# A change to a kernel

A Trainium2 kernel in raw Bass for eight cores. Each change is traced through the code before it is run; then its result is given, and at the end why.

## The inputs

From the reference program:

~~~python
kernel_name = 'mk_recurrent_d1_jaxref_2048_fd1d37'
def setup_inputs(seed: int = 0):
    np.random.seed(seed)
    _w = jnp.asarray
    def _L0_attn_setup():
        import jax, jax.numpy as jnp
        import numpy as np
        N_EMBD = 2048
        N_Q_HEAD = 16
        N_KV_HEADS = 4
        HEAD_SIZE = N_EMBD // N_Q_HEAD
        GROUP = N_Q_HEAD // N_KV_HEADS
        ROPE_BASE = 10000.0
        def apply_rope(x, seq_offset=0):
            B, H, T, D = x.shape
            half = D // 2
            inv_freq = 1.0 / ROPE_BASE ** (jnp.arange(0, half, dtype=jnp.float32) / half)
            pos = jnp.arange(seq_offset, seq_offset + T, dtype=jnp.float32)
            ang = pos[:, None] * inv_freq[None, :]
            cos = jnp.cos(ang)[None, None].astype(x.dtype)
            sin = jnp.sin(ang)[None, None].astype(x.dtype)
            x1, x2 = (x[..., :half], x[..., half:])
            return jnp.concatenate([x1 * cos - x2 * sin, x2 * cos + x1 * sin], axis=-1)
        key = jax.random.key(seed)
        k0, k1, k2, k3, k4 = jax.random.split(key, 5)
        B, T = (4, 2048)
        s = 1.0 / np.sqrt(N_EMBD)
        x = jax.random.normal(k0, (B, T, N_EMBD), dtype=jnp.float32)
        Wq = jax.random.normal(k1, (N_Q_HEAD * HEAD_SIZE, N_EMBD), dtype=jnp.float32) * s
        Wk = jax.random.normal(k2, (N_KV_HEADS * HEAD_SIZE, N_EMBD), dtype=jnp.float32) * s
        Wv = jax.random.normal(k3, (N_KV_HEADS * HEAD_SIZE, N_EMBD), dtype=jnp.float32) * s
        Wp = jax.random.normal(k4, (N_EMBD, N_Q_HEAD * HEAD_SIZE), dtype=jnp.float32) * s
        return {'x': x, 'Wq': Wq, 'Wk': Wk, 'Wv': Wv, 'Wp': Wp}
    _L0_attn_in = _L0_attn_setup()
    def _L0_ffn_setup():
        import jax, jax.numpy as jnp
        import numpy as np
        ZERO_POINT = 128.0
        def _dequant(wq, scale):
            return (wq.astype(jnp.float32) - ZERO_POINT) * scale[:, None]
        key = jax.random.key(seed)
        ks = jax.random.split(key, 7)
        H, I = (2048, 8192)
        B, S = (2, 2048)
        hidden_state = jax.random.normal(ks[0], (B, S, H), dtype=jnp.float32)
        gate_w = jax.random.randint(ks[1], (I, H), 0, 256, dtype=jnp.int32)
        up_w = jax.random.randint(ks[2], (I, H), 0, 256, dtype=jnp.int32)
        down_w = jax.random.randint(ks[3], (H, I), 0, 256, dtype=jnp.int32)
        gate_scale = jax.random.uniform(ks[4], (I,), dtype=jnp.float32) * 0.02
        up_scale = jax.random.uniform(ks[5], (I,), dtype=jnp.float32) * 0.02
        down_scale = jax.random.uniform(ks[6], (H,), dtype=jnp.float32) * 0.02
        return {'hidden_state': hidden_state, 'gate_w': gate_w, 'gate_scale': gate_scale, 'up_w': up_w, 'up_scale': up_scale, 'down_w': down_w, 'down_scale': down_scale}
    _L0_ffn_in = _L0_ffn_setup()
    _d = {
        "L0_attn_x": _L0_attn_in["x"],
        "L0_attn_Wq": _L0_attn_in["Wq"],
        "L0_attn_Wk": _L0_attn_in["Wk"],
        "L0_attn_Wv": _L0_attn_in["Wv"],
        "L0_attn_Wp": _L0_attn_in["Wp"],
        "L0_ffn_gate_w": _L0_ffn_in["gate_w"],
        "L0_ffn_gate_scale": _L0_ffn_in["gate_scale"],
        "L0_ffn_up_w": _L0_ffn_in["up_w"],
        "L0_ffn_up_scale": _L0_ffn_in["up_scale"],
        "L0_ffn_down_w": _L0_ffn_in["down_w"],
        "L0_ffn_down_scale": _L0_ffn_in["down_scale"],
    }
    _x0 = _d["L0_attn_x"]
    _d["L0_attn_x"] = jax.random.normal(jax.random.fold_in(jax.random.key(seed), 1), (8, 2048, 2048), dtype=_x0.dtype)
    del _x0
    return _d
~~~

## The kernel

This version passes the check below. Parts that the changes do not touch are left out, as marked.

~~~python
import numpy as np
from contextlib import ExitStack
import concourse.bass as bass
import concourse.mybir as mybir
from concourse.bass_utils import run_bass_kernel_spmd
from concourse.alu_op_type import AluOpType as OP
F32 = mybir.dt.float32
BF16 = mybir.dt.bfloat16
I32 = mybir.dt.int32
AF = mybir.ActivationFunctionType
AX = mybir.AxisListType.X
T = 2048
CD = 2048
FI = 8192
NT = 16
NCC = 16
NIC = 64
NU = 256
NP = NU // 2
SC = float(1.0 / np.sqrt(128.0))
KB = 1024
SEM_NAMES = (
    ["cst", "msk", "tab", "a_st", "a_mv", "a_sd", "a_rc", "a_mb", "a_xn", "a_tp", "a_ev",
     "kv_mm", "rp", "v_ev", "q_mm", "wv_ld", "prep", "t_sum", "kt_ld", "v_ld",
# ... lines 25 to 31 stand in the diff
    + [f"wq_ld{r}" for r in range(2)] + [f"w_ld{r}" for r in range(2)]
    + [f"qp_ld{r}" for r in range(2)] + [f"y_st{r}" for r in range(2)]
# ... lines 34 to 41 stand in the diff
    return g, tt, h4, 128 * (tt + 1)
def chunks(u):
    s = unit(u)[3]
# ... lines 45 to 50 left out
NS = 128
F16 = mybir.dt.float16
YORD = [0, 1, 2, 3]
CJOBS = ([(cb, jc) for cb in range(4) for jc in YORD[0:2]]
         + [(cb, jc) for jc in YORD[2:4] for cb in range(4)]
         + [(cb, jc) for cq in range(1, 4) for jc in YORD for cb in range(4 * cq, 4 * cq + 4)])
CBANK = [5, 7, 6, 0, 1, 2, 3, 4]
def y_last(jc):
    return max(p for p in range(NP) if unit(2 * p)[1] // 4 == jc)
def step(n):
    return n // 4, n // 2, n % 2, n % 4 >= 2
def early(n):
    return [] if n in (32, 64, 96) else [2 * n]
def late(n):
# ... lines 65 to 70 stand in the diff
    S = {n: es.enter_context(nc.semaphore(n)) for n in SEM_NAMES}
    def din(name, shape, dt):
        return nc.dram_tensor(name, shape, dt, kind="ExternalInput").ap()
    x_d = din("x", [T, CD], F32)
    xT_d = din("xT", [CD, T], F32)
# ... lines 76 to 81 left out
    dw_d = din("dw", [32, 128, 4096], I32)
# ... lines 83 to 85 left out
    cos_d = din("cost", [128, T], F32)
    sin_d = din("sint", [128, T], F32)
    idn_d = din("idn", [128, 128], BF16)
# ... lines 89 to 100 stand in the diff
    idh = small("idh_s", 128, F16)
    msk = small("msk_s", 128, BF16)
    gs_c = small("gs_c", 64)
# ... lines 104 to 109 stand in the diff
    rc = [small(f"rc{r}", 1) for r in range(4)]
    mb = [small(f"mb{r}", 1) for r in range(4)]
    nm2 = [small(f"nm2_{r}", 2) for r in range(4)]
    nm = [small(f"nm{r}", 1) for r in range(4)]
    ls2 = [small(f"ls2_{r}", 2) for r in range(4)]
    ls = [small(f"ls{r}", 1) for r in range(4)]
    rl = [small(f"rl{r}", 1) for r in range(4)]
    def at(name, kb, cols, dt):
        with ExitStack() as tmp:
            if kb:
                tmp.enter_context(nc.sbuf_tensor(f"pad_{name}", [128, int(kb * KB)],
                                                 mybir.dt.uint8))
            return tmp.enter_context(nc.sbuf_tensor(name, [128, cols], dt))
    def bank(name, b, n, dt=F32):
        with ExitStack() as tmp:
            if b:
                tmp.enter_context(nc.psum_tensor(f"pad_{name}", [128, 512 * b], F32))
            return tmp.enter_context(
                nc.psum_tensor(name, [128, (512 if dt == F32 else 1024) * n], dt))
# ... lines 129 to 151 left out
    ga = [at(f"ga{r}", 144 + 2 * r, 512, F32) for r in range(8)]
    KT = at("KT", 176, T, BF16)
    V = at("V", 180, NT * 128, BF16)
    s1 = [at(f"s1_{r}", 184 + 2 * r, 512, F32) for r in range(2)]
    s5 = at("s5", 188, 512, F32)
    rr = at("rr", 190, 512, F32)
    qq = at("qq", 192, 512, F32)
    hs = [at(f"hs{r}", (194, 195, 196, 197, 200, 202, 203, 204)[r], 512, BF16) for r in range(8)]
    qp = [at(f"qp{r}", 198 + r, 512, BF16) for r in range(2)]
    ys = [at(f"ys{r}", 201 + 0.5 * r, 256, BF16) for r in range(2)]
    wp = [at(f"wp{r}", (160, 164, 168, 172, 144, 148, 152, 156)[r], 2048, BF16)
# ... lines 163 to 174 stand in the diff
    o_ps = bank("o_ps", 4, 1)
    X_ps = bank("X_ps", 5, 1)
# ... lines 177 to 184 stand in the diff
        return YC[jc][:, hd * 512:hd * 512 + 512]
    def sync_program(e):
        for tt in range(NT):
# ... lines 188 to 193 left out
        for q in range(64):
            h, jc = q // 4, q % 4
            e.wait_ge(S["rp"], 4 * (16 + q + 1))
            e.dma_start(q_scr[h // 4, :, 4 * jc:4 * jc + 4, h % 4, :],
                        qst[jc][:].rearrange("p (a t) -> p a t", a=4)
                        ).then_inc(S[f"q_st{jc}"], 16)
# ... lines 200 to 207 left out
        for n in range(NS):
# ... lines 209 to 214 left out
            if n in (32, 64, 96):
                load_kt(e, n // 32)
# ... lines 217 to 232 stand in the diff
        store_y(e, NS - 1)
# ... lines 234 to 269 stand in the diff
            e.wait_ge(S["s_mm"], CH0[4 * (b - 1)])
        if b == 0:
# ... lines 272 to 283 left out
    def transpose_p(e, u):
        g, tt, h4, s = unit(u)
# ... lines 286 to 291 left out
                :, 0:tt + 1, (u % 2) * 128:(u % 2) * 128 + 128],
            E[u % 2][:, 0:s]).then_inc(S[f"tr{u % 4}"], 16)
# ... lines 294 to 326 stand in the diff
            e.wait_ge(S[f"xld{t}"], 16)
            e.dma_start(wk[j][:], wk_d[j]).then_inc(S[f"wk_ld{j}"], 16)
# ... lines 329 to 339 left out
        for n in range(NS):
# ... lines 341 to 353 left out
            e.tensor_tensor(qq[:], qq[:], s5[:], OP.add).then_inc(S["c22"], 1)
# ... lines 355 to 357 left out
        e.wait_ge(S["hh"], 4 * 64)
        e.wait_ge(S["c_mm"], 8)
# ... lines 360 to 379 stand in the diff
        e.dma_start(wq[h % 2][:], wq_d[h]).then_inc(S[f"wq_ld{h % 2}"], 16)
    def load_wp(e, cb):
        e.dma_start(wp[cb % 8][:], wp_d[cb]).then_inc(S[f"wp_ld{cb % 8}"], 16)
    def load_w(e, mt):
        e.dma_start(raw[mt % 2][:], (uw_d if mt % 2 else gw_d)[mt // 2]
                    ).then_inc(S[f"w_ld{mt % 2}"], 16)
    def t_sum(e, i, dst, x, y):
        if i > 1:
            e.wait_ge(S["t_sum"], i - 1)
        e.tensor_tensor(dst, x, y, OP.subtract).then_inc(S["t_sum"], 1)
# ... lines 390 to 409 left out
    def ln_tail(e, tt):
# ... lines 411 to 415 left out
        e.scalar_tensor_tensor(mb[tt % 4][:], mv[tt % 4][:, 0:1], -1.0, rc[tt % 4][:],
                               OP.mult, OP.mult).then_inc(S["a_mb"], 1)
    def rope(e, i, ps, jc, dst, scale):
        a, b = t1[i % 2], t2[i % 2]
        c0, c1 = jc * 512, jc * 512 + 512
        e.wait_ge(S[f"cos_ld{jc}"], 32)
        if i >= 2:
            e.wait_ge(S["rp"], 4 * (i - 1))
        e.scalar_tensor_tensor(a[:], ps[:], scale, cos_b[:, c0:c1], OP.mult, OP.mult
                               ).then_inc(S["rp"], 1)
        e.scalar_tensor_tensor(b[0:64, :], ps[64:128, :], scale, sin_b[64:128, c0:c1],
                               OP.mult, OP.mult).then_inc(S["rp"], 1)
        e.scalar_tensor_tensor(b[64:128, :], ps[0:64, :], scale, sin_b[0:64, c0:c1],
                               OP.mult, OP.mult).then_inc(S["rp"], 1)
        e.wait_ge(S["rp"], 4 * i + 3)
        e.tensor_tensor(dst, a[:], b[:], OP.add).then_inc(S["rp"], 1)
    def w_sub(e, mt):
        e.wait_ge(S[f"w_ld{mt % 2}"], 16 * (mt // 2 + 1))
        e.tensor_scalar(raw[mt % 2][:], raw[mt % 2][:], -128.0, None, OP.add
                        ).then_inc(S["w_sub"], 1)
    def w_sums(e, mt, first):
        w, z = raw[mt % 2], ws[mt % 2]
        a11, a12, a21, a22 = (w[:, i * 1024:i * 1024 + 1024] for i in range(4))
        z1, z2, z3, z4 = (z[:, i * 1024:i * 1024 + 1024] for i in range(4))
        e.wait_ge(S["w_sub"], mt + 1)
        if first:
            if mt >= 2:
                e.wait_ge(S["p3"], 2 * (mt - 1))
            e.tensor_tensor(z1, a21, a22, OP.add).then_inc(S["w_sum"], 1)
            e.wait_ge(S["w_sum"], 4 * mt + 1)
            e.tensor_tensor(z2, z1, a11, OP.subtract).then_inc(S["w_sum"], 1)
        else:
            e.tensor_tensor(z3, a11, a21, OP.subtract).then_inc(S["w_sum"], 1)
            e.wait_ge(S["w_sum"], 4 * mt + 2)
            e.tensor_tensor(z4, a12, z2, OP.subtract).then_inc(S["w_sum"], 1)
    def row_max(e, u):
# ... lines 452 to 459 left out
        if len(ch) == 2:
            e.wait_ge(S["mx"], CH0[u + 1])
            e.tensor_tensor(nm[u % 4][:], nm2[u % 4][:, 0:1], nm2[u % 4][:, 1:2],
                            OP.min).then_inc(S["nmin"], 1)
    def normalise(e, u):
        ch, s = chunks(u), unit(u)[3]
        e.wait_ge(S["ex"], CH0[u + 1])
        if len(ch) == 2:
            e.tensor_tensor(ls[u % 4][:], ls2[u % 4][:, 0:1], ls2[u % 4][:, 1:2],
                            OP.add).then_inc(S["lsum"], 1)
# ... lines 470 to 474 left out
        e.tensor_scalar(E[u % 2][:, 0:s], E[u % 2][:, 0:s], rl[u % 4][:], None,
                        OP.mult).then_inc(S["nrm"], 1)
    def h_part(e, n, i, src):
        k2, mt, half, up = step(n)
# ... lines 479 to 491 stand in the diff
            ln_tail(e, tt)
        for c in range(4):
# ... lines 494 to 522 left out
        for n in range(NS):
            k2, mt, half, up = step(n)
# ... lines 525 to 529 left out
            e.tensor_tensor(rr[:], Y_ps[:], s1[n % 2][:], OP.add).then_inc(S["r"], 1)
# ... lines 531 to 538 left out
            e.tensor_tensor(qq[:], Y_ps[:], s1[n % 2][:], OP.add).then_inc(S["q"], 1)
# ... lines 540 to 548 left out
            e.tensor_tensor(rr[:], Z_ps[:], rr[:], OP.add).then_inc(S["c12"], 1)
# ... lines 550 to 553 left out
            e.tensor_tensor(s1[n % 2][:], Y_ps[:], s1[n % 2][:], OP.add
                            ).then_inc(S["c21"], 1)
            if up:
                e.wait_ge(S["c12"], n + 1)
                h_part(e, n, 2, rr)
            if more:
                if half:
# ... lines 561 to 603 stand in the diff
            e.wait_ge(S["a_rc"], tt - 3)
        e.activation(sd[tt % 4][:], mv[tt % 4][:, 1:2], AF.Sqrt, bias=eps_c[:], scale=1.0
                     ).then_inc(S["a_sd"], 1)
    def ln_apply(e, tt):
# ... lines 608 to 610 left out
        e.activation(xnb[tt % 2][:], xr[tt % 4][:], AF.Identity, bias=mb[tt % 4][:],
                     scale=rc[tt % 4][:]).then_inc(S["a_xn"], 1)
    def xnT_evict(e, tt):
        e.wait_ge(S["a_tp"], tt + 1)
        e.activation(XC[tt // 4][:].rearrange("p (c t) -> p c t", c=NCC)[
                         :, :, (tt % 4) * 128:(tt % 4 + 1) * 128],
                     tp[tt % 2][:].rearrange("p (c t) -> p c t", c=NCC),
                     AF.Identity).then_inc(S["a_ev"], 1)
    def v_evict(e, tt):
# ... lines 620 to 623 left out
        e.activation(vst[i][:], jb[i][:], AF.Identity).then_inc(S["v_ev"], 1)
    def kv_store(e, c, i):
        e.wait_ge(S["rp"], 4 * (4 * c + i + 1))
# ... lines 627 to 637 left out
    def y_evict(e, p):
# ... lines 639 to 641 left out
        e.activation(ys[p % 2][:], o_ps[:, 0:256], AF.Identity).then_inc(S["y_ev"], 1)
    def exps(e, u):
# ... lines 644 to 652 left out
        for i, (a, b) in enumerate(ch):
            e.activation(E[u % 2][:, a:b], sc[(CH0[u] + i) % 2][:, 0:b - a], AF.Exp,
                         bias=nm[u % 4][:], accum_out=ls2[u % 4][:, i:i + 1]
                         ).then_inc(S["ex"], 1)
    def gate_part(e, n, i, src):
        k2, mt, half, up = step(n)
        if k2 >= 1:
            e.wait_ge(S["hh"], 4 * (2 * (k2 - 1) + half) + i + 1)
        k = 2 * k2 + h_place(i)[0]
        e.activation(ga[4 * half + i][:], src[:], AF.Silu, scale=gs_c[:, k:k + 1]
                     ).then_inc(S["ga"], 1)
    def scalar_program(e):
        e.dma_start(idh[:], idh_d).then_inc(S["cst"], 16)
        cos_load(e, 0)
        e.dma_start(gs_c[:], gs_d).then_inc(S["tab"], 16)
        e.dma_start(us_c[:], us_d).then_inc(S["tab"], 16)
# ... lines 669 to 675 stand in the diff
            if tt >= 1:
                xnT_evict(e, tt - 1)
# ... lines 678 to 680 left out
        for c in range(4):
            t0 = 4 * c + 4
            if t0 < NT:
                ln_sqrt(e, t0 + 1)
                xnT_evict(e, t0)
# ... lines 686 to 708 left out
        for n in range(NS):
            k2, mt, half, up = step(n)
# ... lines 711 to 713 left out
            e.activation(s1[n % 2][:], X_ps[:], AF.Identity).then_inc(S["s1"], 1)
# ... lines 715 to 720 left out
            e.activation(s5[:], Z_ps[:], AF.Identity).then_inc(S["s5"], 1)
# ... lines 722 to 738 left out
            if not up:
                e.wait_ge(S["c21"], n + 1)
                gate_part(e, n, 3, s1[n % 2])
        exps(e, 2 * NS - 1)
        y_evict(e, NP - 1)
        for j, (cb, jc) in enumerate(CJOBS):
# ... lines 745 to 768 stand in the diff
            e.wait_ge(S["a_ev"], tt - 1)
        for cc in range(NCC):
# ... lines 771 to 773 left out
    def rows_job(e, dst, w, jc, done):
        for cc in range(NCC):
            i = e.matmul(dst[:], w[:, cc * 128:(cc + 1) * 128], xcol(cc, jc * 512, 512),
                         start=(cc == 0), stop=(cc == NCC - 1))
        i.then_inc(done, 1)
# ... lines 779 to 786 left out
    def v_job(e, c, i):
        tt = 4 * c + i
        if tt == 0:
            e.wait_ge(S["wv_ld"], 64)
        e.wait_ge(S["rp"], 4 * tt + 3)
# ... lines 792 to 795 left out
    def product(e, ps, w, blk, x, first, done):
# ... lines 797 to 800 left out
        i.then_inc(done, 1)
    def scores(e, u):
        g, tt, h4, s = unit(u)
# ... lines 804 to 808 left out
        for i, (a, b) in enumerate(chunks(u)):
# ... lines 810 to 812 left out
            for c0 in range(a, b, 512):
                c1 = min(c0 + 512, b)
# ... lines 815 to 820 left out
    def pv(e, p):
        g, tt, h4, s = unit(2 * p)
# ... lines 823 to 834 left out
    def proj_job(e, j):
        cb, jc = CJOBS[j]
        e.wait_ge(S[f"wp_ld{cb % 8}"], 16 * (cb // 8 + 1))
        if cb == 0:
            e.wait_ge(S[f"yc_ld{jc}"], 16)
        if j >= 8:
            e.wait_ge(S["c_ev"], j - 7)
        elif j == 0:
            piece_read(e, NS - 1, 0)
        elif j == 1:
            e.wait_ge(S["c12"], NS)
        elif j == 2:
            e.wait_ge(S["c21"], NS)
        elif j <= 6:
            e.wait_ge(S["ex"], CH0[NU])
        else:
            e.wait_ge(S["y_ev"], NP)
        for hd in range(NCC):
# ... lines 853 to 866 stand in the diff
            x_transposes(e, tt)
        for c in range(4):
# ... lines 869 to 876 left out
        for q in range(64):
            h, jc = q // 4, q % 4
# ... lines 879 to 882 left out
            else:
                e.wait_ge(S["rp"], 4 * (16 + q - 4) + 3)
            rows_job(e, jb[q % 4], wq[h % 2], jc, S["q_mm"])
        e.wait_ge(S["rp"], 4 * 80)
        e.wait_ge(S["msk"], 32)
        for n in range(NS):
            k2, mt, half, up = step(n)
# ... lines 890 to 892 left out
            e.wait_ge(S["w_sub"], mt + 1)
# ... lines 894 to 896 left out
            e.wait_ge(S["w_sum"], 4 * mt + 2)
# ... lines 898 to 903 left out
            e.wait_ge(S["w_sum"], 4 * mt + 3)
# ... lines 905 to 908 left out
            e.wait_ge(S["w_sum"], 4 * mt + 4)
            e.wait_ge(S["s5"], n + 1)
            product(e, Z_ps, z, 3, x["B22"], False, S["p3"])
            e.wait_ge(S["q"], n + 1)
            product(e, Y_ps, w, 3, x["T4"], False, S["p4"])
# ... lines 914 to 916 left out
                scores(e, u)
        for j in range(64):
# ... lines 919 to 945 stand in the diff
            sync_program(e)
        @block.gpsimd
# ... lines 948 to 960 left out
def _consts():
# ... lines 962 to 968 left out
    idh = (ii == jj).astype(np.float16)
    msk = np.where(jj > ii, -1e30, 0.0).astype(ml_dtypes.bfloat16)
    return (np.ascontiguousarray(cos.astype(np.float32)),
            np.ascontiguousarray(sin.astype(np.float32)),
            np.ascontiguousarray(idn), np.ascontiguousarray(idh), np.ascontiguousarray(msk))
def _slabs(w, rows, dt):
    w = np.asarray(w, dt)
    o, i = w.shape
    w = w.reshape(o // rows, rows, i // 128, 128).transpose(0, 3, 2, 1)
    return np.ascontiguousarray(w).reshape(o // rows, 128, (i // 128) * rows)
# ... lines 979 to 987 stand in the diff
           L0_ffn_down_w, L0_ffn_down_scale):
    x = np.ascontiguousarray(np.asarray(L0_attn_x, dtype=np.float32))
    cosf, sinf, idn, idh, msk = _consts()
    common = {
        "wq": _slabs(L0_attn_Wq, 128, np.float32),
        "wk": _slabs(L0_attn_Wk, 128, np.float32),
        "wv": _slabs(L0_attn_Wv, 512, np.float32).reshape(128, 8192),
# ... lines 995 to 1001 stand in the diff
            np.asarray(L0_ffn_up_scale, np.float32).reshape(64, 128).T),
        "ds": np.ascontiguousarray(
            np.asarray(L0_ffn_down_scale, np.float32).reshape(16, 128).T),
        "cost": cosf, "sint": sinf, "idn": idn, "idh": idh, "msk": msk,
    }
    in_maps = [dict(common, x=np.ascontiguousarray(x[b]),
                    xT=np.ascontiguousarray(x[b].T)) for b in range(8)]
# ... lines 1009 to 1017 left out
~~~

## The check

Each version is built for the chip and then run in the instruction-level simulator with its race detector on. The run must end, and the outputs must be finite and agree with the reference within bounds. A version can fail by a data race, a semaphore race, a deadlock, NaN or inf, wrong values, a read of memory that it has not written, or a refusal by the build. The simulator fills memory that was never written with NaN and refuses most reads of bytes that still belong to an earlier tile.

## Change 1, to the kernel above

~~~diff
--- before.py
+++ after.py
@@ -25,7 +25,9 @@
      "p1", "p2", "p3", "p4", "p5", "p6", "p7", "w_sub", "w_sum",
      "s1", "s5", "r", "q", "c22", "c12", "c21", "ga", "hh",
      "s_mm", "pv_mm", "mx", "nmin", "ex", "lsum", "rcl", "nrm", "y_ev",
-     "c_mm", "c_ev", "d_mm", "d_grp", "d_sub", "e_g", "e_sg", "e_o"]
+     "h_t", "c_mm", "c_ev", "d_mm", "d_sub", "d_sum",
+     "d_y1", "d_xa", "d_x1", "d_z1", "d_y2", "d_x2", "d_z2", "d_y3",
+     "e_g", "e_sg", "e_o0", "e_o1"]
     + [f"xld{r}" for r in range(4)] + [f"wk_ld{r}" for r in range(4)]
     + [f"cos_ld{r}" for r in range(4)] + [f"q_st{r}" for r in range(4)]
     + [f"k_st{r}" for r in range(4)] + [f"v_st{r}" for r in range(4)]
@@ -34,8 +36,8 @@
     + [f"yc_ld{r}" for r in range(4)]
     + [f"tr{r}" for r in range(4)] + [f"h_st{r}" for r in range(8)]
     + [f"wp_ld{r}" for r in range(8)] + [f"s_st{r}" for r in range(4)]
-    + [f"hT_ld{r}" for r in range(8)] + [f"wd_ld{r}" for r in range(4)]
-    + [f"xs_ld{r}" for r in range(4)] + [f"o_st{r}" for r in range(4)]
+    + [f"tb_ld{r}" for r in range(11)] + [f"wd_ld{r}" for r in range(3)]
+    + [f"xs_ld{r}" for r in range(2)] + [f"o_st{r}" for r in range(4)]
 )
 def unit(u):
     g, tt, h4 = u // 64, (u % 64) // 4, u % 4
@@ -65,6 +67,19 @@
     return [2 * n, 2 * n + 1] if n in (32, 64, 96) else [2 * n + 1]
 def h_place(i):
     return ((0, 0), (1, 1), (0, 1), (1, 0))[i]
+ND = 64
+HBLK = {"T2": 0, "B11": 1, "T1": 2, "T3": 3, "B21": 4, "B22": 5, "T4": 6}
+HSLOT = {"B11": 0, "B22": 1, "B21": 3, "T1": 0, "T3": 2, "T2": 1, "T4": 3}
+NTB = 11
+def dstep(d):
+    return d // 32, (d // 8) % 4, d % 8
+PARTS = {d: [] for d in range(ND + 1)}
+for _i, _qs in enumerate([[0], [1], [2], [3], [4], [5], [6], [7, 8], [9, 10], [11, 12],
+                          [13, 14], [15]]):
+    PARTS[25 + _i] += [(0, _q) for _q in _qs]
+for _i, _qs in enumerate([[0, 1], [2], [3, 4], [5], [6, 7], [8], [9, 10],
+                          [11, 12, 13, 14, 15]]):
+    PARTS[57 + _i] += [(1, _q) for _q in _qs]
 def build_program():
     nc = bass.Bass("TRN2", target_bir_lowering=False)
     es = ExitStack()
@@ -89,12 +104,12 @@
     idh_d = din("idh", [128, 128], F16)
     msk_d = din("msk", [128, 128], BF16)
     out_d = nc.dram_tensor("out", [CD, T], F32, kind="ExternalOutput").ap()
-    h_scr = nc.dram_tensor("h_scr", [FI, T], BF16, kind="Internal").ap()
+    h_scr = nc.dram_tensor("h_scr", [2, 4, 7, 128, 4096], BF16, kind="Internal").ap()
     s_scr = nc.dram_tensor("s_scr", [CD, T], BF16, kind="Internal").ap()
     k_scr = nc.dram_tensor("k_scr", [4, 128, T], BF16, kind="Internal").ap()
     v_scr = nc.dram_tensor("v_scr", [4, 128, NT, 128], BF16, kind="Internal").ap()
     q_scr = nc.dram_tensor("q_scr", [4, 128, NT, 4, 128], BF16, kind="Internal").ap()
-    y_scr = nc.dram_tensor("y_scr", [4, 128, 16, 512], BF16, kind="Internal").ap()
+    y_scr = nc.dram_tensor("y_scr", [4, 16, 128, 512], BF16, kind="Internal").ap()
     def small(name, cols, dt=F32):
         return es.enter_context(nc.sbuf_tensor(name, [128, cols], dt))
     idn = small("idn_s", 128, BF16)
@@ -104,6 +119,7 @@
     us_c = small("us_c", 64)
     ds_c = small("ds_c", 16)
     eps_c = small("eps_c", 1)
+    zp_c = small("zp_c", 1)
     st = [small(f"st{r}", 24) for r in range(2)]
     mv = [small(f"mv{r}", 2) for r in range(4)]
     sd = [small(f"sd{r}", 1) for r in range(4)]
@@ -163,12 +179,14 @@
           for r in range(8)]
     sst = [at(f"sst{r}", 184 + r, 512, BF16) for r in range(4)]
     YC = [at(f"YC{c}", (64, 80, 32, 96)[YORD.index(c)], 8192, BF16) for c in range(4)]
-    hT = at("hT", 0, NIC * 1024, BF16)
-    wd = [at(f"wd{r}", (128, 140, 148, 156)[r], 4096, BF16) for r in range(4)]
-    xs = [at(f"xs{r}", 164 + 4 * r, 1024, F32) for r in range(4)]
-    sv = [at(f"sv{r}", 180 + 2 * r, 1024, BF16) for r in range(4)]
-    gg = [at(f"gg{r}", 188 + 2 * r, 512, F32) for r in range(4)]
-    oo = [at(f"oo{r}", 196 + 2 * r, 512, F32) for r in range(4)]
+    TR = [at(f"TR{r}", (0, 8, 16, 24, 48, 56, 112, 120, 196, 32, 40)[r], 4096, BF16)
+          for r in range(NTB)]
+    wd = [at(f"wd{r}", (128, 176, 160)[r], 4096, F16) for r in range(3)]
+    wz = [at(f"wz{r}", (136, 168)[r], 4096, F16) for r in range(2)]
+    acc = [at(f"acc{r}", 64 + 4 * r if r < 12 else 144 + 4 * (r - 12), 1024, F32)
+           for r in range(16)]
+    sv = [at(f"sv{r}", 184 + 2 * r, 1024, BF16) for r in range(2)]
+    xs = [at(f"xs{r}", 188 + 4 * r, 1024, F32) for r in range(2)]
     tp = [bank(f"tp{r}", 2 * r, 2, F16) for r in range(2)]
     jb = [bank(f"jb{r}", 4 + r, 1) for r in range(4)]
     sc = [bank(f"sc{r}", 2 * r, 2) for r in range(2)]
@@ -177,8 +195,9 @@
     Y_ps = bank("Y_ps", 6, 1)
     Z_ps = bank("Z_ps", 7, 1)
     c_ps = [bank(f"c_ps{r}", r, 1) for r in range(8)]
-    d_ps = [bank(f"d_ps{r}", r, 1) for r in range(8)]
-    hT3 = hT[:].rearrange("p (i t) -> p i t", i=NIC)
+    DY = [bank(f"DY{r}", (5, 0)[r], 1) for r in range(2)]
+    DX = [bank(f"DX{r}", (7, 1)[r], 1) for r in range(2)]
+    DZ = [bank(f"DZ{r}", (6, 2)[r], 1) for r in range(2)]
     def xcol(cc, t0, n):
         return XC[t0 // 512][:, cc * 512 + t0 % 512:cc * 512 + t0 % 512 + n]
     def y_col(hd, jc):
@@ -217,16 +236,19 @@
             if n >= 2:
                 store_y(e, n - 2)
             if n >= 1 and step(n - 1)[3]:
-                for i in range(4):
-                    store_h(e, n - 1, i)
+                for blk in ("B11", "B22", "B21"):
+                    store_h(e, n - 1, blk)
+            if n >= 5 and n % 4 in (1, 2):
+                for blk in ("T1", "T3", "T2", "T4"):
+                    store_h(e, n - 3, blk)
             if n in (32, 64, 96):
                 load_v(e, n // 32)
             if early(n):
                 transpose_p(e, 2 * n)
         transpose_p(e, 2 * NS - 1)
         store_y(e, NS - 2)
-        for i in range(4):
-            store_h(e, NS - 1, i)
+        for blk in ("B11", "B22", "B21"):
+            store_h(e, NS - 1, blk)
         e.wait_ge(S["p4"], NS)
         if y_last(YORD[2]) < NS - 1:
             load_yc(e, YORD[2])
@@ -234,36 +256,24 @@
         if y_last(YORD[2]) == NS - 1:
             load_yc(e, YORD[2])
         load_yc(e, YORD[3])
+        for n in (NS - 2, NS - 1):
+            for blk in ("T1", "T3", "T2", "T4"):
+                store_h(e, n, blk)
         for r in range(8):
-            e.wait_ge(S[f"h_st{r}"], 16 * 32)
+            e.wait_ge(S[f"h_st{r}"], 16 * (32 if r % 4 == 2 else 64))
         e.wait_ge(S["c_mm"], 16)
-        for ig in (0, 1, 3, 7):
-            load_hT(e, 0, ig)
-        e.wait_ge(S["c_mm"], 52)
-        load_hT(e, 0, 4)
-        e.wait_ge(S["c_mm"], 60)
-        load_hT(e, 0, 2)
-        load_hT(e, 0, 5)
+        for b in range(9):
+            load_tb(e, b)
         e.wait_ge(S["c_mm"], 64)
-        load_hT(e, 0, 6)
-        for r in range(4):
-            e.wait_ge(S[f"s_st{r}"], 16 * 16)
-        for n in range(8):
-            half, st4 = n // 4, n % 4
-            for hl in range(4):
-                hb = 4 * st4 + hl
-                if n > 0:
-                    e.wait_ge(S["e_o"], 8 * (n - 1) + 2 * hl + 2)
-                e.dma_start(xs[hl][:], xT_d[hb * 128:(hb + 1) * 128,
-                                            half * 1024:(half + 1) * 1024]
-                            ).then_inc(S[f"xs_ld{hl}"], 16)
-                e.dma_start(sv[hl][:], s_scr[hb * 128:(hb + 1) * 128,
-                                             half * 1024:(half + 1) * 1024]
-                            ).then_inc(S[f"xs_ld{hl}"], 16)
-            if n == 3:
-                for ig in range(8):
-                    piece_used(e, 24 + ig)
-                    load_hT(e, 1, ig)
+        for b in range(9, 56):
+            if b >= NTB:
+                ph, j = (b - NTB) // 7, (b - NTB) % 7
+                e.wait_ge(S["d_mm"], 7 * (8 * ph + 7) + j + 1)
+            load_tb(e, b)
+    def load_tb(e, b):
+        ph = b // 7
+        e.dma_start(TR[b % NTB][:], h_scr[ph // 4, ph % 4, b % 7]
+                    ).then_inc(S[f"tb_ld{b % NTB}"], 16)
     def load_qp(e, b):
         g, tt = b // 16, b % 16
         if b >= 2:
@@ -294,33 +304,26 @@
     def store_y(e, p):
         g, tt, h4, s = unit(2 * p)
         e.wait_ge(S["y_ev"], p + 1)
-        e.dma_start(y_scr[tt // 4, :, 4 * g + h4:4 * g + h4 + 2,
-                          (tt % 4) * 128:(tt % 4) * 128 + 128],
+        e.dma_start(y_scr[tt // 4, 4 * g + h4:4 * g + h4 + 2, :,
+                          (tt % 4) * 128:(tt % 4) * 128 + 128].rearrange("h p t -> p h t"),
                     ys[p % 2][:].rearrange("p (h t) -> p h t", h=2)
                     ).then_inc(S[f"y_st{p % 2}"], 16)
     def load_yc(e, jc):
         e.wait_ge(S["y_st0"], 16 * (y_last(jc) // 2 + 1))
         e.wait_ge(S["y_st1"], 16 * (y_last(jc) // 2 + 1))
-        e.dma_start(YC[jc][:], y_scr[jc].rearrange("p h t -> p (h t)")
+        e.dma_start(YC[jc][:].rearrange("p (h t) -> p h t", h=16),
+                    y_scr[jc].rearrange("h p t -> p h t")
                     ).then_inc(S[f"yc_ld{jc}"], 16)
-    def store_h(e, n, i):
+    def store_h(e, n, blk):
         k2, mt, half, up = step(n)
-        il, tl = h_place(i)
-        k, jc, b = 2 * k2 + il, 2 * half + tl, 2 * k2 + half
-        e.wait_ge(S["hh"], 4 * b + i + 1)
-        e.dma_start(h_scr[k * 128:(k + 1) * 128, jc * 512:(jc + 1) * 512],
+        b, i = 2 * k2 + half, HSLOT[blk]
+        if blk[0] == "B":
+            e.wait_ge(S["hh"], 4 * b + i + 1)
+        else:
+            e.wait_ge(S["h_t"], 4 * b + ("T1", "T3", "T2", "T4").index(blk) + 1)
+        kk = k2 % 8
+        e.dma_start(h_scr[half, k2 // 8, HBLK[blk], :, kk * 512:kk * 512 + 512],
                     hs[4 * half + i][:]).then_inc(S[f"h_st{4 * half + i}"], 16)
-    def piece_used(e, q):
-        n, ig = q // 8, q % 8
-        if ig < 7:
-            e.wait_ge(S["d_grp"], 7 * n + ig + 1)
-        else:
-            e.wait_ge(S["d_mm"], 8 * n + 8)
-    def load_hT(e, half, ig):
-        e.dma_start(hT3[:, 8 * ig:8 * ig + 8, :],
-                    h_scr[ig * 1024:(ig + 1) * 1024, half * 1024:(half + 1) * 1024]
-                    .rearrange("(i p) t -> p i t", p=128)
-                    ).then_inc(S[f"hT_ld{ig}"], 16)
     def gpsimd_program(e):
         for j in range(4):
             t = (1, 2, 3, 3)[j]
@@ -360,20 +363,54 @@
         for cb in range(4, 8):
             load_wp(e, cb)
         e.wait_ge(S["pv_mm"], NP)
-        e.dma_start(wd[0][:], dw_d[0]).then_inc(S["wd_ld0"], 16)
+        load_wd(e, 0)
         e.wait_ge(S["c_mm"], 16)
         for cb in range(8, 12):
             load_wp(e, cb)
+        load_wd(e, 1)
         e.wait_ge(S["c_mm"], 32)
         for cb in range(12, 16):
             load_wp(e, cb)
-        e.wait_ge(S["c_mm"], 64)
-        for q in range(1, 64):
-            if q >= 4:
-                piece_used(e, q - 4)
-            e.dma_start(wd[q % 4][:], dw_d[q % 32]).then_inc(S[f"wd_ld{q % 4}"], 16)
+        e.wait_ge(S["c_mm"], 48)
+        load_wd(e, 2)
+        for d in range(ND):
+            if 1 <= d and d + 2 < ND:
+                e.wait_ge(S["d_mm"], 7 * d)
+                load_wd(e, d + 2)
+            for half, q in PARTS[d + 1]:
+                load_xs(e, half, q)
+            for half, q in PARTS[d]:
+                if on_pool(half, q):
+                    add_x(e, half, q)
+        for half, q in PARTS[ND]:
+            if on_pool(half, q):
+                add_x(e, half, q)
         for r in range(4):
-            e.wait_ge(S[f"o_st{r}"], 16 * 16)
+            e.wait_ge(S[f"o_st{r}"], 16 * 8)
+    def load_wd(e, d):
+        e.dma_start(wd[d % 3][:], dw_d[d % 32]).then_inc(S[f"wd_ld{d % 3}"], 16)
+    def part_done(e, g):
+        e.wait_ge(S[f"e_o{g % 2}"], g // 2 + 1)
+    def load_xs(e, half, q):
+        g = 16 * half + q
+        if g >= 2:
+            part_done(e, g - 2)
+        else:
+            for r in range(4):
+                e.wait_ge(S[f"s_st{r}"], 16 * 16)
+        e.dma_start(xs[g % 2][:], xT_d[q * 128:(q + 1) * 128,
+                                       half * 1024:(half + 1) * 1024]
+                    ).then_inc(S[f"xs_ld{g % 2}"], 16)
+        e.dma_start(sv[g % 2][:], s_scr[q * 128:(q + 1) * 128,
+                                        half * 1024:(half + 1) * 1024]
+                    ).then_inc(S[f"xs_ld{g % 2}"], 16)
+    def on_pool(half, q):
+        return half == 1 and q % 2 == 1
+    def add_x(e, half, q):
+        g = 16 * half + q
+        e.wait_ge(S["e_sg"], g + 1)
+        e.tensor_tensor(acc[q][:], acc[q][:], xs[g % 2][:], OP.add
+                        ).then_inc(S[f"e_o{g % 2}"], 1)
     def load_wq(e, h):
         if h >= 2:
             e.wait_ge(S["q_mm"], 4 * (h - 1))
@@ -479,13 +516,29 @@
         b, k = 2 * k2 + half, 2 * k2 + h_place(i)[0]
         e.wait_ge(S["ga"], 4 * b + i + 1)
         if k2 >= 1:
-            e.wait_ge(S[f"h_st{4 * half + i}"], 16 * k2)
+            e.wait_ge(S[f"h_st{4 * half + i}"], 16 * k2 * (1 if i == 2 else 2))
         e.scalar_tensor_tensor(hs[4 * half + i][:], src[:], us_c[:, k:k + 1], ga[4 * half + i][:],
                                OP.mult, OP.mult).then_inc(S["hh"], 1)
+    def h_diffs(e, n):
+        k2, mt, half, up = step(n)
+        b = 2 * k2 + half
+        b11, b22, b12, b21 = (hs[4 * half + i] for i in range(4))
+        e.wait_ge(S["hh"], 4 * b + 4)
+        e.wait_ge(S[f"h_st{4 * half}"], 16 * (2 * k2 + 1))
+        e.tensor_tensor(b11[:], b12[:], b11[:], OP.subtract).then_inc(S["h_t"], 1)
+        e.wait_ge(S["h_t"], 4 * b + 1)
+        e.tensor_tensor(b12[:], b22[:], b12[:], OP.subtract).then_inc(S["h_t"], 1)
+        e.wait_ge(S["h_t"], 4 * b + 2)
+        e.wait_ge(S[f"h_st{4 * half + 1}"], 16 * (2 * k2 + 1))
+        e.tensor_tensor(b22[:], b22[:], b11[:], OP.subtract).then_inc(S["h_t"], 1)
+        e.wait_ge(S["h_t"], 4 * b + 3)
+        e.wait_ge(S[f"h_st{4 * half + 3}"], 16 * (2 * k2 + 1))
+        e.tensor_tensor(b21[:], b21[:], b22[:], OP.subtract).then_inc(S["h_t"], 1)
     def piece_read(e, n, i):
         k2, mt, half, up = step(n)
         e.wait_ge(S["hh" if up else "ga"], 4 * (2 * k2 + half) + i + 1)
     def vector_program(e):
+        e.memset(zp_c[:], -128.0).then_inc(S["prep"], 1)
         e.memset(eps_c[:], 1e-5).then_inc(S["prep"], 1)
         for tt in range(5):
             ln_head(e, tt)
@@ -561,43 +614,101 @@
                     w_sums(e, mt + 1, False)
                 else:
                     w_sub(e, mt + 1)
+            if n >= 4 and n % 4 < 2:
+                h_diffs(e, n - 2)
+            if n == NS - 1:
+                h_diffs(e, n - 1)
             for u in late(n):
                 row_max(e, u)
             if up:
                 e.wait_ge(S["c21"], n + 1)
                 h_part(e, n, 3, s1[n % 2])
         normalise(e, 2 * NS - 1)
+        h_diffs(e, NS - 1)
         for j, (cb, jc) in enumerate(CJOBS):
             e.wait_ge(S["c_mm"], j + 1)
             if j >= 4:
                 e.wait_ge(S[f"s_st{j % 4}"], 16 * (j // 4))
             e.tensor_copy(sst[j % 4][:], c_ps[CBANK[j % 8]][:]).then_inc(S["c_ev"], 1)
             if j == 60:
-                sub_d(e, 0)
-        sub_d(e, 1)
-        for q in range(64):
-            n, ig = q // 8, q % 8
-            if q + 2 < 64:
-                sub_d(e, q + 2)
-            if ig == 7:
-                for b in range(8):
-                    combine(e, 8 * n + b)
-    def sub_d(e, q):
-        e.wait_ge(S[f"wd_ld{q % 4}"], 16 * (q // 4 + 1))
-        e.tensor_scalar(wd[q % 4][:], wd[q % 4][:], -128.0, None, OP.add
-                        ).then_inc(S["d_sub"], 1)
-    def combine(e, i):
-        n, b = i // 8, i % 8
-        hl, jl = b // 2, b % 2
-        e.wait_ge(S["e_g"], i + 1)
-        e.wait_ge(S[f"xs_ld{hl}"], 32 * (n + 1))
-        if i >= 4:
-            e.wait_ge(S[f"o_st{i % 4}"], 16 * (i // 4))
-        e.tensor_tensor(oo[i % 4][:], gg[i % 4][:], sv[hl][:, jl * 512:jl * 512 + 512],
-                        OP.mult).then_inc(S["e_sg"], 1)
-        e.wait_ge(S["e_sg"], i + 1)
-        e.tensor_tensor(oo[i % 4][:], oo[i % 4][:], xs[hl][:, jl * 512:jl * 512 + 512],
-                        OP.add).then_inc(S["e_o"], 1)
+                d_sums(e, 0, True)
+                d_sums(e, 0, False)
+        for d in range(ND):
+            half, ph, rp = dstep(d)
+            c1, c2 = acc[2 * rp], acc[2 * rp + 1]
+            y, x, z = DY[d % 2], DX[d % 2], DZ[d % 2]
+            if ph:
+                e.wait_ge(S["d_mm"], 7 * d + 1)
+                e.wait_ge(S["d_z2"], d - 7)
+                e.tensor_tensor(c1[:, 512:1024], y[:], c1[:, 512:1024], OP.add
+                                ).then_inc(S["d_y1"], 1)
+            e.wait_ge(S["d_mm"], 7 * d + 2)
+            e.wait_ge(S["d_y1"], d + 1)
+            if ph == 0:
+                e.wait_ge(S["d_x1"], d + 1)
+            e.tensor_tensor(c1[:, 512:1024], x[:], c1[:, 512:1024], OP.add
+                            ).then_inc(S["d_xa"], 1)
+            if ph:
+                e.wait_ge(S["d_y2"], d - 7)
+                e.wait_ge(S["d_y3"], d - 7)
+                e.tensor_tensor(c2[:].rearrange("p (b t) -> p b t", b=2),
+                                x[:, None, :].to_broadcast([128, 2, 512]),
+                                c2[:].rearrange("p (b t) -> p b t", b=2), OP.add
+                                ).then_inc(S["d_x1"], 1)
+            e.wait_ge(S["d_mm"], 7 * d + 3)
+            e.wait_ge(S["d_x1"], d + 1)
+            e.tensor_tensor(c2[:, 512:1024], z[:], c2[:, 512:1024], OP.add
+                            ).then_inc(S["d_z1"], 1)
+            e.wait_ge(S["d_mm"], 7 * d + 4)
+            e.wait_ge(S["d_z1"], d + 1)
+            e.tensor_tensor(c2[:, 512:1024], y[:], c2[:, 512:1024], OP.add
+                            ).then_inc(S["d_y2"], 1)
+            if d + 1 < ND:
+                d_sums(e, d + 1, True)
+            if ph:
+                e.wait_ge(S["d_mm"], 7 * d + 5)
+                e.wait_ge(S["d_x2"], d - 7)
+                e.tensor_tensor(c1[:, 0:512], x[:], c1[:, 0:512], OP.add
+                                ).then_inc(S["d_x2"], 1)
+            if d + 1 < ND:
+                d_sums(e, d + 1, False)
+            e.wait_ge(S["d_mm"], 7 * d + 6)
+            e.wait_ge(S["d_xa"], d + 1)
+            e.tensor_tensor(c1[:, 512:1024], z[:], c1[:, 512:1024], OP.add
+                            ).then_inc(S["d_z2"], 1)
+            e.wait_ge(S["d_mm"], 7 * d + 7)
+            e.wait_ge(S["d_x1"], d + 1)
+            e.tensor_tensor(c2[:, 0:512], y[:], c2[:, 0:512], OP.add
+                            ).then_inc(S["d_y3"], 1)
+            for part in PARTS[d]:
+                combine(e, *part)
+        for part in PARTS[ND]:
+            combine(e, *part)
+    def d_sums(e, d, first):
+        w, z = wd[d % 3], wz[d % 2]
+        a11, a12, a21, a22 = (w[:, i * 1024:i * 1024 + 1024] for i in range(4))
+        z1, z2, z3, z4 = (z[:, i * 1024:i * 1024 + 1024] for i in range(4))
+        e.wait_ge(S["d_sub"], d + 1)
+        if first:
+            if d >= 2:
+                e.wait_ge(S["d_mm"], 7 * (d - 2) + 6)
+            elif d == 1:
+                e.wait_ge(S["c_mm"], 64)
+            e.tensor_tensor(z1, a21, a22, OP.add).then_inc(S["d_sum"], 1)
+            e.wait_ge(S["d_sum"], 4 * d + 1)
+            e.tensor_tensor(z2, z1, a11, OP.subtract).then_inc(S["d_sum"], 1)
+        else:
+            e.tensor_tensor(z3, a11, a21, OP.subtract).then_inc(S["d_sum"], 1)
+            e.wait_ge(S["d_sum"], 4 * d + 2)
+            e.tensor_tensor(z4, a12, z2, OP.subtract).then_inc(S["d_sum"], 1)
+    def combine(e, half, q):
+        g = 16 * half + q
+        e.wait_ge(S["e_g"], g + 1)
+        e.wait_ge(S[f"xs_ld{g % 2}"], 32 * (g // 2 + 1))
+        e.tensor_tensor(acc[q][:], acc[q][:], sv[g % 2][:], OP.mult
+                        ).then_inc(S["e_sg"], 1)
+        if not on_pool(half, q):
+            add_x(e, half, q)
     def ln_sqrt(e, tt):
         e.wait_ge(S["a_mv"], tt + 1)
         if tt >= 4:
@@ -669,7 +780,7 @@
         e.dma_start(ds_c[:], ds_d).then_inc(S["tab"], 16)
         e.dma_start(idn[:], idn_d).then_inc(S["msk"], 16)
         e.dma_start(msk[:], msk_d).then_inc(S["msk"], 16)
-        e.wait_ge(S["prep"], 1)
+        e.wait_ge(S["prep"], 2)
         for tt in range(4):
             ln_sqrt(e, tt)
             ln_apply(e, tt)
@@ -745,24 +856,53 @@
             e.wait_ge(S["c_ev"], j + 1)
             e.dma_start(s_scr[cb * 128:(cb + 1) * 128, jc * 512:(jc + 1) * 512],
                         sst[j % 4][:]).then_inc(S[f"s_st{j % 4}"], 16)
-        for i in range(64):
-            n, b = i // 8, i % 8
-            hb = 4 * (n % 4) + b // 2
-            e.wait_ge(S["d_mm"], i + 1)
-            if i >= 4:
-                e.wait_ge(S["e_sg"], i - 3)
-            e.activation(gg[i % 4][:], d_ps[b][:], AF.Silu, scale=ds_c[:, hb:hb + 1]
+            if j == 48:
+                sub_d(e, 0)
+        for d in range(ND):
+            half, ph, rp = dstep(d)
+            c1, c2 = acc[2 * rp], acc[2 * rp + 1]
+            y, x = DY[d % 2], DX[d % 2]
+            if ph == 0:
+                e.wait_ge(S["d_mm"], 7 * d + 1)
+                if half:
+                    e.wait_ge(S[f"o_st{2 * rp % 4}"], 16 * (2 * rp // 4 + 1))
+                e.activation(c1[:, 512:1024], y[:], AF.Identity).then_inc(S["d_y1"], 1)
+                e.wait_ge(S["d_mm"], 7 * d + 2)
+                if half:
+                    e.wait_ge(S[f"o_st{(2 * rp + 1) % 4}"], 16 * ((2 * rp + 1) // 4 + 1))
+                e.activation(c2[:].rearrange("p (b t) -> p b t", b=2),
+                             x[:, None, :].to_broadcast([128, 2, 512]), AF.Identity
+                             ).then_inc(S["d_x1"], 1)
+            if d >= 1 and dstep(d - 1)[1] == 3:
+                silus(e, d - 1)
+            if d + 1 < ND:
+                sub_d(e, d + 1)
+            if ph == 0:
+                e.wait_ge(S["d_mm"], 7 * d + 5)
+                e.activation(c1[:, 0:512], x[:], AF.Identity).then_inc(S["d_x2"], 1)
+            if d >= 1:
+                for part in PARTS[d - 1]:
+                    out_store(e, *part)
+        silus(e, ND - 1)
+        for part in PARTS[ND - 1] + PARTS[ND]:
+            out_store(e, *part)
+    def sub_d(e, d):
+        e.wait_ge(S[f"wd_ld{d % 3}"], 16 * (d // 3 + 1))
+        e.activation(wd[d % 3][:], wd[d % 3][:], AF.Identity, bias=zp_c[:], scale=1.0
+                     ).then_inc(S["d_sub"], 1)
+    def silus(e, d):
+        half, ph, rp = dstep(d)
+        for i, done in ((0, ("d_x2", "d_z2")), (1, ("d_y2", "d_y3"))):
+            q = 2 * rp + i
+            for sem in done:
+                e.wait_ge(S[sem], d + 1)
+            e.activation(acc[q][:], acc[q][:], AF.Silu, scale=ds_c[:, q:q + 1]
                          ).then_inc(S["e_g"], 1)
-            if i >= 2:
-                out_store(e, i - 2)
-        out_store(e, 62)
-        out_store(e, 63)
-    def out_store(e, i):
-        n, b = i // 8, i % 8
-        hb, t0 = 4 * (n % 4) + b // 2, (n // 4) * 1024 + (b % 2) * 512
-        e.wait_ge(S["e_o"], i + 1)
-        e.dma_start(out_d[hb * 128:(hb + 1) * 128, t0:t0 + 512], oo[i % 4][:]
-                    ).then_inc(S[f"o_st{i % 4}"], 16)
+    def out_store(e, half, q):
+        g = 16 * half + q
+        part_done(e, g)
+        e.dma_start(out_d[q * 128:(q + 1) * 128, half * 1024:(half + 1) * 1024], acc[q][:]
+                    ).then_inc(S[f"o_st{g % 4}"], 16)
     def x_transposes(e, tt):
         e.wait_ge(S["a_xn"], tt + 1)
         if tt >= 2:
@@ -853,14 +993,20 @@
             m = e.matmul(c_ps[CBANK[j % 8]][:], wp[cb % 8][:, hd * 128:(hd + 1) * 128],
                          y_col(hd, jc), start=(hd == 0), stop=(hd == NCC - 1))
         m.then_inc(S["c_mm"], 1)
-    def down_mm(e, q, il, b):
-        n, ig = q // 8, q % 8
-        hl, jl = b // 2, b % 2
-        ic = 8 * ig + il
-        return e.matmul(d_ps[b][:], wd[q % 4][:, il * 512 + hl * 128:
-                                              il * 512 + hl * 128 + 128],
-                        hT[:, ic * 1024 + jl * 512:ic * 1024 + jl * 512 + 512],
-                        start=(ic == 0), stop=(ic == NIC - 1))
+    def down_product(e, d, ps, w, blk, h, first):
+        tb = 7 * (d // 8) + HBLK[h]
+        if d % 8 == 0:
+            e.wait_ge(S[f"tb_ld{tb % NTB}"], 16 * (tb // NTB + 1))
+        for kk in range(8):
+            i = e.matmul(ps[:], w[:, blk * 1024 + kk * 128:blk * 1024 + kk * 128 + 128],
+                         TR[tb % NTB][:, kk * 512:kk * 512 + 512],
+                         start=(first and kk == 0), stop=(kk == 7), skip_group_check=True)
+        i.then_inc(S["d_mm"], 1)
+    def bank_free(e, d, sem, b):
+        if d >= 2:
+            e.wait_ge(S[sem], d - 1)
+        else:
+            e.wait_ge(S["c_ev"], 57 + 3 * d + b)
     def tensor_program(e):
         e.wait_ge(S["cst"], 16)
         for tt in range(4):
@@ -919,27 +1065,27 @@
             if j == 3:
                 pv(e, NP - 1)
             proj_job(e, j)
-        for q in range(64):
-            n, ig = q // 8, q % 8
-            e.wait_ge(S["d_sub"], q + 1)
-            e.wait_ge(S[f"hT_ld{ig}"], 16 * (n // 4 + 1))
-            if ig in (0, 7):
-                for b in range(8):
-                    if ig == 0 and n == 0:
-                        e.wait_ge(S["c_ev"], 56 + CBANK.index(b) + 1)
-                    elif ig == 0:
-                        e.wait_ge(S["e_g"], 8 * (n - 1) + b + 1)
-                    for il in range(8):
-                        m = down_mm(e, q, il, b)
-                    if ig == 7:
-                        m.then_inc(S["d_mm"], 1)
-                if ig == 0:
-                    m.then_inc(S["d_grp"], 1)
-            else:
-                for il in range(8):
-                    for b in range(8):
-                        m = down_mm(e, q, il, b)
-                m.then_inc(S["d_grp"], 1)
+        for d in range(ND):
+            w, z = wd[d % 3], wz[d % 2]
+            y, x, zp = DY[d % 2], DX[d % 2], DZ[d % 2]
+            e.wait_ge(S["d_sum"], 4 * d + 2)
+            bank_free(e, d, "d_y3", 0)
+            down_product(e, d, y, z, 1, "T2", True)
+            bank_free(e, d, "d_x2", 1)
+            down_product(e, d, x, w, 0, "B11", True)
+            bank_free(e, d, "d_z2", 2)
+            down_product(e, d, zp, z, 0, "T1", True)
+            e.wait_ge(S["d_sum"], 4 * d + 3)
+            e.wait_ge(S["d_y1"], d + 1)
+            down_product(e, d, y, z, 2, "T3", False)
+            e.wait_ge(S["d_xa"], d + 1)
+            e.wait_ge(S["d_x1"], d + 1)
+            down_product(e, d, x, w, 1, "B21", False)
+            e.wait_ge(S["d_sum"], 4 * d + 4)
+            e.wait_ge(S["d_z1"], d + 1)
+            down_product(e, d, zp, z, 3, "B22", False)
+            e.wait_ge(S["d_y2"], d + 1)
+            down_product(e, d, y, w, 3, "T4", False)
     with nc.Block() as block:
         @block.sync
         def _(e):
@@ -979,9 +1125,9 @@
 def _pairs(w):
     w = np.asarray(w, np.int32).reshape(32, 2, 128, 2, 8, 128).transpose(0, 5, 1, 3, 4, 2)
     return np.ascontiguousarray(w).reshape(32, 128, 4096)
-def _pieces(w):
-    w = np.asarray(w, np.int32).reshape(4, 512, 8, 8, 128).transpose(0, 2, 4, 3, 1)
-    return np.ascontiguousarray(w).reshape(32, 128, 4096)
+def _down(w):
+    w = np.asarray(w, np.int32).reshape(8, 2, 128, 4, 8, 2, 128)
+    return np.ascontiguousarray(w.transpose(3, 0, 6, 1, 5, 4, 2)).reshape(32, 128, 4096)
 _NC_CACHE = [None]
 def kernel(L0_attn_x, L0_attn_Wq, L0_attn_Wk, L0_attn_Wv, L0_attn_Wp,
            L0_ffn_gate_w, L0_ffn_gate_scale, L0_ffn_up_w, L0_ffn_up_scale,
@@ -995,7 +1141,7 @@
         "wp": _slabs(L0_attn_Wp, 128, np.float32),
         "gw": _pairs(L0_ffn_gate_w),
         "uw": _pairs(L0_ffn_up_w),
-        "dw": _pieces(L0_ffn_down_w),
+        "dw": _down(L0_ffn_down_w),
         "gs": np.ascontiguousarray(
             np.asarray(L0_ffn_gate_scale, np.float32).reshape(64, 128).T),
         "us": np.ascontiguousarray(
~~~

### Trace

**1. The diff in order.**
- Semaphores: `h_t`, `d_sum`, `d_y1` to `d_y3`, `e_o0`/`e_o1`, `tb_ld*`; `wd_ld` and `xs_ld` shrink.
- Schedule: `ND = 64`, `HBLK`, `HSLOT`, `dstep`, and `PARTS`, with entries at 25..36 (half 0) and 57..64 (half 1).
- DRAM: `h_scr` becomes seven blocks per (half, phase); `y_scr` is transposed.
- SBUF: `TR`, `wd`, `wz`, `acc`, `sv`, `xs`, `zp_c`. PSUM: `DY` (5,0), `DX` (7,1), `DZ` (6,2).
- Sync: `store_h` by block, `load_tb`. Pool: `load_wd`, `load_xs`, half the additions of x.
- Vector: `h_diffs`, `d_sums`, the accumulating adds, `combine`. Scalar: `sub_d`, phase-0 evictions, `silus`, `out_store`. Tensor: seven products per step. Host: `_down`.

**2. Algebra.** `h_diffs` leaves T1 = b12-b11 in slot 0, T3 = b22-b12 in slot 2, T2 = b22-T1 in slot 1 and T4 = b21-T2 in slot 3, which agrees with `HSLOT`. Products in order: S2·T2, a11·B11, S1·T1, S3·T3, a12·B21, S4·B22, a22·T4.

Bank Y holds P6, then P6+P7, then P6+P7+P4. X holds P1, then P1+P2. Z holds P5, then P5+P3. Summed as the code adds them: c11 = P1+P2, c12 = P6+P1+P5+P3, c22 = P1+P5+P6+P7, c21 = P1+P6+P7+P4. These are the Winograd forms. The weight sums are integers of magnitude at most about 512, exact in fp16.

**3. Hidden-block slots.** Could a difference overwrite a block still being stored? For n=2 (k2=1, half 0, up... by `step`, k2 = n//4 = 0, half 0, up), `h_diffs` runs on Vector at n=4 and waits `hh` 4 and `h_st0`, `h_st1`, `h_st3` at 16. Sync stores the B blocks at n=3 and the T blocks at n=5. The next `h_part` on those slots, at n=6, waits 32, or 16 for slot 2, which is stored once per round. Totals are 64·16 and 32·16, as `16 * (32 if r % 4 == 2 else 64)` says. The tail covers 126 and 127 on both queues.

**4. SBUF reuse.** `TR0..7` take 0-32, 48-64 and 112-128 KiB after `c_mm` 16, the areas hT pieces 0, 1, 3, 7 took at that same wait. `TR8` (196-204) covers hs, qp and ys, after the `h_st` totals and the last `load_yc`, which waits both `y_st`. `TR9`, `TR10` are YC[2], loaded after `c_mm` 64. `wd[1]` covers KT and V after `pv_mm` NP; `wd[2]` covers wp0 and wp1 after `c_mm` 48, when cb 8..11 are finished. `wz[1]` waits `c_mm` 64. The owner of 136-144 before `wz[0]` is in left-out lines.

**5. Banks.** For d=0, `bank_free` waits `c_ev` 57, 58, 59, the evictions of banks 5, 7, 6. For d=1, 60, 61, 62 free banks 0, 1, 2. From d=2, the last read of step d-2 is waited for. Each mid-group read precedes the next write by `d_y1`, `d_xa`/`d_x1`, `d_z1` and `d_y2`. The Trainium skill's PSUM page allows a synchronised mid-group read and lets later matmuls without the clearing flag add where the bit is set.

**6. Two engines on one semaphore.** `d_x2` is raised by Scalar for phase 0 and by Vector otherwise. Can Vector's d=8 increment precede Scalar's d=7 one? Before it, Vector runs `d_sums(9, True)`, which waits `d_sub` 10; Scalar issues `sub_d(9)` after its d=7 `d_x2`. The Trainium skill's tensor-engine page gives ACT a strict FIFO. At d=32, Scalar waits `d_mm` 229, which needs `d_sum` 131, raised by Vector after its d=31 `d_x2`. Both of these handovers are ordered.

**7. Accumulator reuse between halves.** At d=32 Scalar waits `o_st0` and `o_st1` at 16 for parts 0 and 1, which it stored at iterations 26 and 27. At d=39 it waits for parts 14 and 15, stored at 36 and 37. No wait there precedes its own store.

**8. x loads on Pool, half 0.** At d=26, `load_xs(0, 2)` has g=2 and waits `part_done(0)`: `e_o0` ≥ 1. Vector does that add at the end of its d=25. At d=32, g=9 and 10 wait for g=7 and 8, which Vector combines at the end of d=32; Pool had already issued `load_wd(34)`. `on_pool` is false throughout this half, so every awaited add is Vector's. The half drains.

**9. x loads on Pool, half 1.** Now `return half == 1 and q % 2 == 1` sends odd parts to Pool itself. Does Pool ever wait for an add of its own that comes later? Its loop body is `load_wd`, then `load_xs` for `PARTS[d + 1]`, then `add_x` for `PARTS[d]`.
- d=56: loads g=16, 17, waiting for g=14, 15, long finished.
- d=57: loads g=18, waiting for g=16 (Vector, d=57), then adds g=17. `e_o1` has 8 from half 0, so it becomes 9.
- d=58: loads g=19, which waits `e_o1` ≥ 17//2+1 = 9, met; then g=20, waiting for g=18 (Vector). `PARTS[58]` is q=2, so no Pool add.
- d=59: `load_wd(61)`, then `PARTS[60]` = [(1,5)], g=21. `part_done(e, 19)` is `e.wait_ge(S["e_o1"], 10)`.

The tenth increment belongs to g=19, that is (1,3), which is in `PARTS[59]`. Vector's `combine` only multiplies it, because `if not on_pool(half, q):` skips the add. Pool's `add_x(1, 3)` stands after the blocked load in the same iteration. Pool waits for its own later instruction.

**10. What follows.** Nothing else raises `e_o1`. Pool never reaches `load_wd(62)`, so `sub_d(62)` never gets its `wd_ld2`. Scalar stops even earlier, at d=60, where `out_store` of (1,3) waits for `e_o1` 10. The same order would bite again at d=63: g=29 waits for g=27, and both are in `PARTS[64]`, whose adds follow all its loads.

**11. Remaining places.** `load_tb(b)` for b ≥ 11 waits for the last product of the slot's former block; the index j follows `HBLK`, which is the product order. b=11 waits `d_mm` 50, the d=7 use of block 0. `zp_c` is written before `prep` reaches 2, which Scalar awaits. The int32 to fp16 load is issued from Pool, where the Trainium skill's DMA page places casts. Whether an fp16 stationary with a bf16 moving operand is accepted the Trainium skill does not say; the dtypes of the earlier `raw` and `ws` are in left-out lines.

**12. Weighing.** The Pool self-wait at d=59 is fixed by the program order of one queue and holds on every schedule. The printed lines show no earlier race or wrong value. The forecast is a hang late in the down projection; a build refusal over mixed operand types is the smaller alternative.

Verdict before the run: it deadlocks (chance of passing: 3 in 100).

### Result

The version failed with a semaphore race.

~~~text
SemaphoreRace: Activation (I-16620) waits for semaphore $241 o_st0 >= 16, which can be met by Activation (I-16568) (incremented it to 16) and also by Activation (I-16608) (incremented it to 32): on hardware the wait may pass after either.
~~~

## Trying a fix

Scalar's wait `o_st0 >= 16` at d=32 protects acc[0]. It counts the store of g=0, issued at d=26, but the store of g=4, issued at d=30, also adds 16 to `o_st0` and may already have taken it to 32. That second increment is ordered neither after the wait nor after the first: nothing here makes the second store wait for the first. The old `combine` waited for `o_st{i % 4}` before each reuse; the change dropped that. Every reused `o_st` has the slip. A repair must order store g after the completion of g-4. A wait in `out_store` covers all four semaphores without adding any. Separately, step 9's self-wait remains: `load_xs` waits for adds Pool issues later, so Pool's add of g-2 must move before that wait.

~~~diff
--- before.py
+++ after.py
@@ -380,10 +380,5 @@
             for half, q in PARTS[d + 1]:
                 load_xs(e, half, q)
-            for half, q in PARTS[d]:
-                if on_pool(half, q):
-                    add_x(e, half, q)
-        for half, q in PARTS[ND]:
-            if on_pool(half, q):
-                add_x(e, half, q)
+        add_x(e, 1, 15)
         for r in range(4):
             e.wait_ge(S[f"o_st{r}"], 16 * 8)
@@ -395,4 +390,6 @@
         g = 16 * half + q
         if g >= 2:
+            if on_pool((g - 2) // 16, (g - 2) % 16):
+                add_x(e, (g - 2) // 16, (g - 2) % 16)
             part_done(e, g - 2)
         else:
@@ -902,4 +899,6 @@
         g = 16 * half + q
         part_done(e, g)
+        if g >= 4:
+            e.wait_ge(S[f"o_st{g % 4}"], 16 * (g // 4))
         e.dma_start(out_d[q * 128:(q + 1) * 128, half * 1024:(half + 1) * 1024], acc[q][:]
                     ).then_inc(S[f"o_st{g % 4}"], 16)
~~~

Each `o_st` increment now follows the preceding one, and Scalar waits only for its own earlier stores. Pool adds g=17, 19, up to 29 just before loading g+2, and g=31 at the end: eight adds, so `e_o1` still reaches 16. Even the load of g=29 in PARTS[64] finds g=27 added. The Vector multiplies needed by these adds use x already loaded. Remaining risk is a later fault, in left-out lines or numerics, hidden by the first message; a pass is likely. Chance of passing: 84 in 100.

The patched version passed the check.

The run confirms that the three hunks together pass; it tested none of them alone, and the patched version was not run on a chip. The `o_st` wait cures the race, and the changed Pool order removes the printed self-wait. The text before the run says that every reused `o_st` has the slip, but only `o_st0`, `o_st1` and `o_st2` do: no uncounted store precedes a wait on `o_st3`, since g=7, for example, is stored at the end of d=33, after that iteration's `o_st3 >= 16`. Ordering every store g after g-4 is therefore sufficient, not required as "must" suggests. The Vector multiplies read `sv`, not x; `combine` waits for both loads. In the new order Scalar holds store g until store g-4 has landed, and Pool adds an odd part of half 1 only when it comes to load part g+2 (g=31 after the loop).

## Why change 1 failed

Among equal DMA increments, as on `o_st0`, one that a wait did not count is harmless only when it is ordered after that wait or after the increments that the wait counted, unless the waiter already knew the value reached. The message names a wait that breaks this rule, and the Trainium skill's DMA page warns that the engine completions of two DMAs sharing a semaphore can mix. Before the change, Vector's `e.wait_ge(S[f"o_st{i % 4}"], 16 * (i // 4))` came ahead of `e_o`, which `out_store` awaited.

On a chip the values could come out wrong: the `activation` into `acc[0]` could overwrite bytes that part 0's store has not read. Not run.

The trace in hindsight. Step 7 went wrong. It closed with "No wait there precedes its own store", checking only that the awaited part had been issued. It assumed the 16 had to come from that store. Listing every increment of the semaphore before d=32 would have shown two stores with no wait between. Step 1 also passed over the removed `o_st` wait in `combine`, and step 12's "no earlier race" inherited the miss. Step 1 further gives Pool half the additions of x; `on_pool` gives it eight of 32.

The Pool self-wait of step 9 does follow from the printed lines, but no run showed it by itself: it lies at d=59, after the race at d=32. The patched version does not have it, since `load_xs` adds g-2 before waiting for it.

Step 10 understates the recurrences: at d=60, g=23 waits for g=21 of `PARTS[60]`, and at d=63 the first blocked load is already g=27, waiting for g=25.

To carry over. When a change moves or removes a wait on a DMA semaphore that several stores share, list all stores issued before each remaining wait. For each store that the wait does not count, check that it is issued only after the stores that the wait counts have completed.
